# A change to a kernel

A Trainium2 kernel in raw Bass. Each change is traced through the code before it is run; then its result is given, and at the end why.

## The inputs

The reference program's inputs, by name, type and shape:

~~~text
L0_attn_x: float32 [1, 8192, 512]
L0_attn_in_proj_w: float32 [2, 2048, 512]
L0_attn_conv_w: float32 [2, 1024, 1, 4]
L0_attn_conv_b: float32 [2, 1024]
L0_attn_x_proj_w: float32 [2, 64, 1024]
L0_attn_dt_proj_w: float32 [2, 1024, 32]
L0_attn_dt_proj_b: float32 [2, 1024]
L0_attn_A_log: float32 [2, 1024, 16]
L0_attn_D: float32 [2, 1024]
L0_attn_out_proj_w: float32 [2, 512, 1024]
L0_ffn_ln_gamma: float32 [512]
L0_ffn_ln_beta: float32 [512]
L0_ffn_mu: float32 [512, 16, 16]
L0_ffn_scale: float32 [1]
L0_ffn_w1: float32 [16, 512, 128]
L0_ffn_b1: float32 [16, 128]
L0_ffn_w2: float32 [16, 128, 512]
L0_ffn_b2: float32 [16, 512]
~~~

## The kernel

This version passes the check below. Parts that the changes do not touch are left out, as marked.

~~~python
from contextlib import ExitStack
import concourse.bass as bass
from concourse import mybir
ALU = mybir.AluOpType
ACT = mybir.ActivationFunctionType
AX_X = mybir.AxisListType.X
F32 = mybir.dt.float32
P = 128
D_MODEL = 512
D_INNER = 1024
STATES = 16
TAPS = 4
RANK = 32
SEQ = 8192
LAYERS = 2
T = 512
J = T // P
NC = SEQ // T
KD = D_MODEL // P
NB = D_INNER // P
HB = NB // 2
GROUPS = 2 * STATES
SCANS = GROUPS * HB
XD = RANK + 2 * STATES
PAR = STATES + TAPS + 3
LN_EPS = 1e-5
NORM_EPS = 1e-12
EXPERTS = 16
SLOTS = 256
HID = 128
RING = 2
# ... lines 32 to 39 stand in the diff
PRODUCTS = {"delta": 1, "conv_half": KD, "conv": TAPS, "out": NB, "x_proj": NB, "delta_next": 1, "turn_c": 1, "gate": KD, "norm": 1}
# ... lines 41 to 51 stand in the diff
HEAD_EXP_AT = {51: ('exp', 1), 117: ('exp_next', 0)}
BFIRST_AT = 24
NORM_SLOTS = (10, 11, 13, 14, 20, 22, 25, 27, 28, 30, 31, 51, 52, 53, 56)
NORM_STEPS = [("sum", j) for j in range(J)] + [("mean", 0)] + [("square", j) for j in range(J)] + [("log", 0), ("rstd", 0)] + [
              ("scale", j) for j in range(J)]
NORM_AT = dict(zip(NORM_SLOTS, NORM_STEPS))
BIAS_AT = 22
# ... lines 59 to 67 stand in the diff
H_RING = 3
B_RING = 2
DEC_RING = 4
BU_RING = 3
def turn_tiles():
    order, carried = [[] for _ in range(SLOTS_BODY)], []
    for s in range(SLOTS_BODY):
        k, j = divmod(s - SUM_LAG, J)
        order[s].append(("state", (k - 1) % GROUPS, j))
        if k < 1:
            carried.append(order[s][-1])
        for hf in range(2):
            if s in Y_AT[hf]:
                order[s].append(("y", hf, Y_AT[hf].index(s)))
                if hf == 1:
# ... lines 83 to 89 stand in the diff
    room = [r + whole / (SLOTS_BODY - 3) for r in room]
    slot, left, end_of = 0, room[0], {}
    work, take = [[] for _ in range(SLOTS_BODY)], [[] for _ in range(2 * SLOTS_BODY)]
    for i, (kind, x, earliest) in enumerate(ORDER):
        if kind == "conv":
            earliest = max(earliest, end_of["conv_half", x] + CONV_LAG + TAKE_LATER.get(("conv_half", x), 0))
        if kind == "x_proj":
            earliest = end_of["conv", NB - 1] + TAKE_LATER.get(("conv", NB - 1), 0) + TAKE_LAG + SILU_LATER[1] + 4
        if kind in ("turn_c", "delta_next"):
            earliest = end_of["x_proj", 0] + XDBL_LAG + TAKE_LATER.get(("x_proj", 0), 0)
        slots = []
        for q in range(PRODUCTS[kind]):
            while left < WEIGHT.get(kind, 1.0) / 2 or slot < earliest:
                slot += 1
                left = min(left, 1.0) + room[slot]
            slots.append(slot)
            left -= WEIGHT.get(kind, 1.0)
        for at in sorted(set(slots)):
            lo = slots.index(at)
            work[at].append((kind, x, i, lo, lo + slots.count(at)))
        end = end_of[kind, x] = slots[-1]
        late = end + TAKE_LAG + TAKE_LATER.get((kind, x), 0)
        if kind == "conv_half":
            take[late - TAPS_LEAD].append(("taps", x, i))
        take[late].append((kind, x, i))
        if kind.startswith("delta") and x % 2 == 1:
            for q, part in enumerate(("exp", "ln")):
                take[late + 1 + q].append((part + kind[5:], x // 2, i))
        if kind == "conv" and x % HB == HB - 1:
            take[late + SILU_LATER[x // HB]].append(("silu_u", x // HB, i))
        if kind == "gate" and x % HB == HB - 1:
            take[late + SILU_LATER[2 + x // HB]].append(("silu_z", x // HB, i))
    return work, take, end_of
WORK, TAKE, END_OF = timetable()
def tiles(first, last, norms):
    kept = [i for i, (kind, _, _) in enumerate(ORDER)
# ... lines 126 to 140 stand in the diff
HALF_C = STATES // 2
C_AT = (108, 10)
class Turns:
    def __init__(self, order):
        self.order = order
        self.index = {t: i for i, t in enumerate(self.order)}
        self.by_dve, self.by_act, dve, act = {}, {}, 0, 0
        for t in self.order:
            self.by_dve[t], self.by_act[t] = dve, act
            if by_act(t):
                act += 1
            else:
                dve += 1
        self.n_dve, self.n_act = dve, act
        self.before, self.at_end = {}, [None] * TURNS
        for t in self.order:
            self.before[t], self.at_end[BANK[t]] = self.at_end[BANK[t]], t
# ... lines 158 to 170 stand in the diff
SUMS_FIRST = [op for op in SUMS if op not in SUMS_CARRIED]
EVERY = [tile for slot in TURN_AT for tile in slot]
# ... lines 173 to 178 stand in the diff
        self.layer = layer
        self.first, self.last = at_start and layer == 0, at_end and layer == LAYERS - 1
        self.enters, self.leaves = at_start and layer > 0, at_end and layer < LAYERS - 1
        self.layer_before = layer - self.enters
        self.layer_next = layer + self.leaves
        self.norms = norms
        self.place, self.n_tiles = tiles(self.first, self.last, norms)
        self.turns = FIRST_TURNS if self.first else END_TURNS if over else ALL_TURNS
        self.sums = SUMS_FIRST if self.first else SUMS_CARRIED if over else SUMS
    def has(self, what):
        return not (self.first and what in NOT_FIRST or self.last and what in NOT_LAST or what == "norm" and not self.norms)
def all_chunks(eng, run):
    for layer in range(LAYERS):
        start, end = layer * NC, layer * NC + NC - 1
        run(start, Kind(layer, at_start=True, norms=layer == 0))
        for G in range(start + 1, end):
            run(G, Kind(layer, norms=G + NORM_AHEAD < NC))
        run(end, Kind(layer, at_end=True))
PROJ_BASE = [PROJ_PROLOGUE]
all_chunks(None, lambda G, kind: PROJ_BASE.append(PROJ_BASE[G] + kind.n_tiles))
def proj_base(G, kind):
    return PROJ_BASE[G]
def turn_base(G, kind):
    return 0 if kind.first else G * TURN_TILES + (TURN_FIRST - TURN_TILES)
def dve_base(G, kind):
    return 0 if kind.first else G * ALL_TURNS.n_dve + (FIRST_TURNS.n_dve - ALL_TURNS.n_dve)
def act_base(G, kind):
    return 0 if kind.first else G * ALL_TURNS.n_act + (FIRST_TURNS.n_act - ALL_TURNS.n_act)
def sum_base(G, kind):
    return 0 if kind.first else G * len(SUMS) + (len(SUMS_FIRST) - len(SUMS))
def mamba_stack(nc, ctx, d, rstd, nmr):
# ... lines 210 to 220 left out
    neg_a = sb("neg_a", [P, STATES, NB])
# ... lines 222 to 224 left out
    ident = sb("ident_m", [P, P])
# ... lines 226 to 231 left out
    delta = sb("delta", [P, NB, T])
# ... lines 233 to 235 left out
    c_next = sb("c_next", [P, J, STATES])
    c_now = sb("c_now", [P, J, STATES])
# ... lines 238 to 240 left out
    h_last = sb("h_last", [P, GROUPS * HB])
    h_first = sb("h_first", [P, 2, STATES, HB])
    a_first = sb("a_first", [P, STATES, HB])
    b_first = sb("b_first", [P, STATES])
    prod = sb("prod", [P, 3, 2, HB * P])
    acc = sb("acc", [P, 2, J, HB * P])
# ... lines 247 to 292 left out
    turn_full = sem("turn_full")
    x_done = sem("x_done")
    v_done = sem("v_done")
    vsum_set = sem("vsum_set")
# ... lines 297 to 308 left out
    G_END = LAYERS * NC
# ... lines 310 to 313 left out
    def y_turned(G, kind, hf, b):
        if hf == 1:
            old = ("y", 0, b + 2) if b < 2 else ("y", 1, b - 2)
            behind = b < 2
        else:
            if b < 2 and kind.first:
                return None
            old, behind = ("y", 1, b + 2) if b < 2 else ("y", 0, b - 2), False
# ... lines 322 to 327 left out
    def _(sp):
# ... lines 329 to 335 left out
        def load_a(l):
            sp.dma_start(par[:, 0:STATES, :], d["par"][l, :, 0:STATES, :]).then_inc(a_weights_in, 16)
# ... lines 338 to 351 left out
        def load_x(dst, G, layer, done):
# ... lines 353 to 357 left out
            sp.dma_start(dst[:], d["xt"][bass.ds(G, 1)].rearrange("a p k t -> (a p) k t")).then_inc(done, 16)
# ... lines 359 to 361 left out
        def load_b(G, k):
            n = G * GROUPS + k
            sp.wait_ge(bu_set, G * PAIRS + (2 * (k - B_RING) + 2 + C_BU))
# ... lines 365 to 376 left out
        def load_u(G, kind, hf, b):
# ... lines 378 to 381 left out
            if free is not None:
                sp.wait_ge(turn_full, free)
            sp.dma_start(u_back[:, n % 2, :], d["u_rows"][X, :, hf * HB + b, :]).then_inc(uback_in[n % 2], 16)
        def body(G, kind, before_last=False):
# ... lines 386 to 436 left out
        for hf in range(2):
            store_u(0, hf)
        for layer in range(LAYERS):
            start, end = layer * NC, layer * NC + NC - 1
# ... lines 441 to 444 left out
            body(end, Kind(layer, at_end=True))
        for b in range(HB):
            load_u(G_END, Kind(LAYERS - 1, over=True), 1, b)
        sp.wait_ge(out_stored, 16 + LAYERS * NC * KD * 16)
    @block.tensor
    def _(pe):
        pe.wait_ge(ident_set, 2)
        def parts(out, operands, part, count):
            for n in range(*part):
                lhs, rhs = operands(n)
                mm = pe.matmul(out[0:lhs.shape[1], :], lhs, rhs, start=n == 0, stop=n == count - 1)
            if part[1] == count:
                mm.then_inc(proj_full, 1)
        def conv_half(out, X, layer, b, part):
# ... lines 459 to 465 left out
        def conv(out, X, b, part):
# ... lines 467 to 469 left out
        def x_proj(out, X, layer, part):
# ... lines 471 to 474 left out
        def gate(out, G, layer, b, part):
# ... lines 476 to 479 left out
        def out_proj(out, ydone, layer, o, part):
            if o == 0 and part[0] == 0:
                pe.wait_ge(out_weights_in, layer * 16 + 16)
                pe.wait_ge(x_done, ydone)
# ... lines 484 to 487 left out
        def turn_c(out, X):
            pe.wait_ge(xdbl_set, X + 1)
            for j in range(J):
                mm = pe.transpose(out[:, j * P:(j + 1) * P], xdbl[:, j * P:(j + 1) * P], ident[:])
            mm.then_inc(proj_full, 1)
# ... lines 493 to 499 left out
        def turn_bank(G, kind, tile):
            turns, dve, act = kind.turns, dve_base(G, kind), act_base(G, kind)
            user = turns.before[tile]
            if user is None and not kind.first:
                turns, dve, act = ALL_TURNS, dve - ALL_TURNS.n_dve, act - ALL_TURNS.n_act
                user = turns.at_end[BANK[tile]]
            if user is not None and by_act(user):
                pe.wait_ge(v_done, act + (turns.by_act[user] + 1 + C_PROD))
            if user is not None and not by_act(user):
                pe.wait_ge(x_done, dve + (turns.by_dve[user] + 1 + C_TURN))
            return turn[:, BANK[tile], :]
        def turn_states(out, G, k, j):
            if j == 0:
                pe.wait_ge(scanned, G * SLOTS_BODY + (HB * k + HB + C_SCAN))
# ... lines 514 to 527 stand in the diff
            what, x, j = tile
            out = turn_bank(G, kind, tile)
# ... lines 530 to 536 stand in the diff
            for j in range(J):
                mm = pe.transpose(out[:, j * P:(j + 1) * P], x_gate[:, j, k * P:(k + 1) * P], ident[:])
            mm.then_inc(proj_full, 1)
        def prologue_bank(n):
            if n >= RING:
                pe.wait_ge(proj_done, n + 1 - RING + C_PROJ)
            return proj[:, n % RING, :]
        X, n = 0, 0
        for k in range(KD):
            turn_rows(prologue_bank(n), 0, k)
            n += 1
        for b in range(NB):
            conv_half(prologue_bank(n), X, 0, b, (0, KD))
# ... lines 550 to 553 left out
        x_proj(prologue_bank(n), X, 0, (0, NB))
        n += 1
        turn_c(prologue_bank(n), X)
# ... lines 557 to 560 left out
        def body(G, kind):
            for s in range(SLOTS_BODY):
                for tile in TURN_AT[s]:
                    if tile in kind.turns.index:
                        turn_tile(G, kind, tile)
                for what, x, i, lo, hi in WORK[s]:
# ... lines 567 to 569 left out
                    if what == "delta":
                        delta_proj(out, G, kind.layer, x)
                    if what == "delta_next":
                        delta_proj(out, G + 1, kind.layer_next, x)
                    if what == "conv_half":
                        conv_half(out, G + 1, kind.layer_next, x, (lo, hi))
                    if what == "conv":
                        conv(out, G + 1, x, (lo, hi))
                    if what == "out":
                        ydone = dve_base(G, kind) + (kind.turns.by_dve["y", 1, HB - 1] + 1 + C_TURN)
                        out_proj(out, ydone, kind.layer_before, x, (lo, hi))
                    if what == "norm":
                        turn_rows(out, G + NORM_AHEAD, x)
                    if what == "x_proj":
                        x_proj(out, G + 1, kind.layer_next, (lo, hi))
                    if what == "turn_c":
                        turn_c(out, G + 1)
                    if what == "gate":
                        gate(out, G, kind.layer, x, (lo, hi))
        all_chunks(pe, body)
        end = Kind(LAYERS - 1, over=True)
        for tile in CARRIED:
            turn_tile(G_END, end, tile)
        done = proj_base(G_END - 1, end) + Kind(LAYERS - 1, at_end=True).n_tiles
        for o in range(KD):
            pe.wait_ge(proj_done, done + o + 1 - RING + C_PROJ)
            out_proj(proj[:, o % RING, :], dve_base(G_END, end) + END_TURNS.by_dve["y", 1, HB - 1] + 1 + C_TURN, LAYERS - 1, o, (0, NB))
    @block.scalar
    def _(act):
# ... lines 599 to 602 left out
        act.sem_inc(v_done, C_PROD)
# ... lines 604 to 608 left out
        def set_a(G, layer):
# ... lines 610 to 612 left out
            act.activation(neg_a[:], par[:, 0:STATES, :], ACT.Exp).then_inc(a_set, 1)
# ... lines 614 to 620 left out
        def set_d(G, kind, hf, b):
# ... lines 622 to 625 left out
            if free is not None:
                act.wait_ge(turn_full, free)
            act.activation(d_diag[:, n % 2, :], ident[:], ACT.Copy, scale=par[:, PAR - 1, hf * HB + b:hf * HB + b + 1]).then_inc(dd_set, 1)
# ... lines 629 to 634 left out
        def conv_half(src, freed, X, b):
# ... lines 636 to 642 left out
        def conv(src, X, b):
# ... lines 644 to 650 left out
        def x_proj(src, X):
# ... lines 652 to 656 left out
            act.dma_start(d["b_rows"][bass.ds(X, 1)].rearrange("a n t -> (a n) t"),
                          xdbl[RANK:RANK + STATES, :]).then_inc(b_stored, 16)
            act.dma_start(d["b_row_first"][X].rearrange("(n o) -> n o", o=1),
                          xdbl[RANK:RANK + STATES, 0:1]).then_inc(bfirst_stored, 16)
            act.copy(spare[:], src[:, 0:1]).then_inc(proj_done, 1)
        def turn_c(src, X):
            act.copy(c_next[:], src.rearrange("p (j r) -> p j r", j=J)[:, :, RANK + STATES:XD]).then_inc(proj_done, 1)
        def delta_parts(src, X, b):
            if b % HB == 0:
                act.wait_ge(bu_set, X * PAIRS + (b // HB * (PAIRS // 2) - PAIRS // 2 + C_BU))
            act.activation(w[:, b, :], src, ACT.Abs)
            act.activation(delta[:, b, :], src, ACT.Relu).then_inc(proj_done, 1)
        def softplus_exp(X, freed, pair):
            act.wait_ge(proj_done, freed)
            act.activation(w[:, 2 * pair:2 * pair + 2, :], w[:, 2 * pair:2 * pair + 2, :], ACT.Exp, scale=-1.0).then_inc(exp_set, 1)
        def softplus_ln(X, pair):
            act.wait_ge(exp_set, X * HB + (pair + 1))
            act.activation(w[:, 2 * pair:2 * pair + 2, :], w[:, 2 * pair:2 * pair + 2, :], ACT.Ln, bias=1.0).then_inc(softplus_set, 1)
        def gate(src, b):
# ... lines 676 to 685 left out
        def norm(X, what, j):
# ... lines 687 to 706 left out
            if what == "scale":
# ... lines 708 to 710 left out
                at = X * J + j
                ins = act.activation(x_gate[:, j, :], x_gate[:, j, :], ACT.Identity, scale=rstd[:, at:at + 1], bias=nmr[:, at:at + 1])
# ... lines 713 to 721 left out
        def decay_of(G, kind, k, b):
            hf, n = divmod(k, STATES)
# ... lines 724 to 727 left out
            act.activation(decay[:, (G * SLOTS_BODY + s) % DEC_RING, 1:T], delta[:, blk, 1:T], ACT.Exp,
                           scale=neg_a[:, n, blk:blk + 1]).then_inc(decay_set, 1)
        def head(G, p):
            k, pr = divmod(p, 2)
            hf, n = divmod(k, STATES)
            if p % (PAIRS // 2) == 0:
                act.wait_ge(hfirst_set, 2 * G + hf + 1)
            act.wait_ge(scanned, G * SLOTS_BODY + (2 * (p - BU_RING) + 2 + C_SCAN))
            act.copy(bu[:, (G * PAIRS + p) % BU_RING, :, 0], h_first[:, hf, n, 2 * pr:2 * pr + 2]).then_inc(head_set, 1)
        def first_exp(n):
            act.wait_ge(exponent_set, n + 1)
            act.activation(a_first[:], a_first[:], ACT.Exp).then_inc(afirst_set, 1)
        def product(G, kind, tile):
            _, k, j = tile
            q, n = k // 2, k % STATES
# ... lines 743 to 753 stand in the diff
            lo = part * HALF_C
            act.copy(c_now[:, :, lo:lo + HALF_C], c_next[:, :, lo:lo + HALF_C]).then_inc(c_set, 1)
        def save_last(G, k):
            act.wait_ge(scanned, G * SLOTS_BODY + (HB * k + HB + C_SCAN))
            act.copy(h_last[:, HB * k:HB * k + HB], h[:, (G * GROUPS + k) % H_RING, :, T - 1]).then_inc(hlast_set, 1)
        exp_tables()
        X, n = 0, 0
        clear_halo(0, C_PROJ)
        act.wait_ge(heads_zero, 1)
        def first_tile(n):
            act.wait_ge(proj_full, n + 1)
            return proj[:, n % RING, :]
        for slot in NORM_AT:
            norm(0, *NORM_AT[slot])
# ... lines 768 to 771 left out
        for b in range(NB):
            if b > 1:
                act.wait_ge(first_conv, b - 1)
            conv_half(first_tile(n), n + C_PROJ, X, b)
            n += 1
            for what, j in late[b * 2:b * 2 + 2]:
                norm(1, what, j)
# ... lines 779 to 782 left out
        for hf in range(2):
            act.wait_ge(first_conv, hf * HB + HB)
            silu_u(n + C_PROJ, hf)
        x_proj(first_tile(n), X)
        n += 1
        turn_c(first_tile(n), X)
# ... lines 789 to 795 left out
        for pair in range(HB // 2):
            softplus_exp(X, n + C_PROJ, pair)
            softplus_ln(X, pair)
        set_a(0, 0)
        def take_tiles(G, position, kind, now, behind):
            for what, x, i in TAKE[position]:
                if what.startswith("taps"):
                    if kind.has("conv_half"):
                        taps(kind.layer_next, x)
                    continue
                if not kind.has({"silu_u": "conv", "silu_z": "gate", "exp": "delta", "ln": "delta",
                                 "exp_next": "delta_next", "ln_next": "delta_next"}.get(what, what)):
                    continue
                place = kind.place[i] - (kind.n_tiles if behind else 0)
# ... lines 810 to 814 left out
                if what == "delta":
# ... lines 816 to 820 left out
                if what == "conv_half":
                    conv_half(src, freed, G + 1, x)
                if what == "conv":
                    conv(src, G + 1, x)
# ... lines 825 to 828 left out
                if what == "norm":
                    store_turned(src, G + NORM_AHEAD, x, freed + 1)
                if what == "x_proj":
                    x_proj(src, G + 1)
                if what == "turn_c":
                    turn_c(src, G + 1)
                if what == "delta_next":
# ... lines 836 to 840 left out
                if what == "gate":
                    gate(src, x)
                if what == "silu_z":
                    silu_z(freed + 1, x)
        def body(G, kind):
            if kind.enters:
                set_a(G, kind.layer)
            if kind.leaves:
                last_half = ORDER.index(("conv_half", NB - 1, 0))
                clear_halo(kind.layer + 1, proj_base(G - 1, Kind(kind.layer)) + (last_half + 1 + C_PROJ))
            for k in range(GROUPS):
                for b in range(HB):
# ... lines 853 to 857 left out
                    if s in HEAD_EXP_AT:
                        what, hf = HEAD_EXP_AT[s]
                        X = G + what.endswith("_next")
                        if X < G_END and X % NC > 0:
                            first_exp(heads_before(X, hf))
                    if b == 0 and k > 1:
                        save_last(G, k - 2)
                    if b == 0 and k < 2 and not kind.first:
                        save_last(G - 1, GROUPS + k - 2)
                    for tile in V_TAKE[s]:
                        if tile in kind.turns.index:
                            product(G, kind, tile)
# ... lines 870 to 882 stand in the diff
                        norm(G + NORM_AHEAD, *NORM_AT[s])
                    if not kind.first:
                        take_tiles(G - 1, SLOTS_BODY + s, Kind(kind.layer_before), (G, kind), True)
                    take_tiles(G, s, kind, (G, kind), False)
        all_chunks(act, body)
        last = Kind(LAYERS - 1, at_end=True)
        for position in range(SLOTS_BODY, 2 * SLOTS_BODY):
            take_tiles(G_END - 1, position, last, (G_END - 1, last), False)
        for tile in CARRIED:
            if by_act(tile):
                product(G_END, Kind(LAYERS - 1, over=True), tile)
        for b in range(HB):
            set_d(G_END, Kind(LAYERS - 1, over=True), 1, b)
        for o in range(KD):
            base = proj_base(G_END - 1, last) + last.n_tiles
            act.wait_ge(proj_full, base + o + 1)
            out_proj(proj[:, o % RING, :], base + o + 1 + C_PROJ, G_END - 1, o)
    @block.gpsimd
    def _(pool):
        pool.sem_inc(bu_set, C_BU)
        pool.sem_inc(w_set, C_W)
        pool.sem_inc(vsum_set, C_PROD)
# ... lines 905 to 913 left out
        pool.memset(ident[:], 0.0).then_inc(ident_set, 1)
        pool.wait_ge(ident_set, 1)
        pool.affine_select(out=ident[:], in_=ident[:], compare_op=ALU.not_equal, fill=1.0, base=0,
# ... lines 917 to 923 left out
        def sum_delta(X, pair):
            lo = 2 * pair
            pool.wait_ge(softplus_set, X * HB + (pair + 1))
            pool.tensor_tensor(delta[:, lo:lo + 2, :], delta[:, lo:lo + 2, :], w[:, lo:lo + 2, :], ALU.add).then_inc(delta_set, 1)
        def product(X, pair):
            lo = 2 * pair
            pool.wait_ge(delta_set, X * HB + (pair + 1))
            pool.wait_ge(u_set, X * 2 + (pair * 2 // HB + 1))
            pool.tensor_tensor(w[:, lo:lo + 2, :], delta[:, lo:lo + 2, :], u[:, lo:lo + 2, :], ALU.mult).then_inc(w_set, 2)
        def inputs(G, k, pr):
            hf, n = divmod(k, STATES)
            blk, s, g = hf * HB + 2 * pr, HB * k + 2 * pr, G * GROUPS + k
# ... lines 936 to 940 left out
            pool.tensor_tensor(bu[:, (G * PAIRS + s // 2) % BU_RING, :, 1:T], w[:, blk:blk + 2, 1:T],
                               b_rep[:, g % B_RING, 1:T].unsqueeze(1).to_broadcast([P, 2, T - 1]), ALU.mult).then_inc(bu_set, 1)
        def first_exponent(X, hf):
# ... lines 944 to 947 left out
            pool.tensor_tensor(a_first[:], neg_a[:, :, blks], delta[:, blks, 0].unsqueeze(1).to_broadcast([P, STATES, HB]),
                               ALU.mult).then_inc(exponent_set, 1)
        def first_state(X, hf):
# ... lines 951 to 953 left out
            if X > 0:
                pool.wait_ge(head_set, (X - 1) * PAIRS + (hf + 1) * (PAIRS // 2))
            pool.tensor_tensor(h_first[:, hf], w[:, blks, 0].unsqueeze(1).to_broadcast([P, STATES, HB]),
                               b_first[:].unsqueeze(2).to_broadcast([P, STATES, HB]), ALU.mult).then_inc(hfirst_set if fresh else first_step, 1)
            if not fresh:
                n = heads_before(X, hf)
                pool.wait_ge(afirst_set, n + 1)
                pool.wait_ge(hlast_set, (X - 1) * GROUPS + (hf + 1) * STATES + C_HS)
                pool.tensor_tensor(a_first[:], a_first[:], h_last[:, hf * STATES * HB:(hf + 1) * STATES * HB].rearrange("p (n b) -> p n b", b=HB),
                                   ALU.mult).then_inc(first_step, 1)
                pool.wait_ge(first_step, 2 * n + 2)
                pool.tensor_tensor(h_first[:, hf], h_first[:, hf], a_first[:], ALU.add).then_inc(hfirst_set, 1)
        def scaled(G, kind, tile, carried):
            turns, base = kind.turns, act_base(G, kind)
            if carried and tile not in CARRIED:
                turns, base = ALL_TURNS, base - ALL_TURNS.n_act
            return base + (turns.by_act[tile] + 1 + C_PROD)
        def add_pair(G, kind, op):
# ... lines 972 to 986 stand in the diff
        first_state(0, 0)
        def delta_w(G, what, pair):
            X = G + what.endswith("_next")
            if what.startswith("sum"):
                sum_delta(X, pair)
            else:
                product(X, pair)
        def body(G, kind):
            for p in range(PAIRS):
                what, pair = W_AT.get(p, ("", 0))
                if what and kind.has(what.replace("sum", "delta").replace("product", "delta")):
                    delta_w(G, what, pair)
                if p == BIAS_AT and kind.norms:
                    bias(G + NORM_AHEAD)
                if p in HEAD_AT:
                    what, hf = HEAD_AT[p]
                    X = G + what.endswith("_next")
                    if what.startswith("exponent") and X < G_END and X % NC > 0:
                        first_exponent(X, hf)
                    if what.startswith("state") and X < G_END:
                        first_state(X, hf)
# ... lines 1008 to 1024 stand in the diff
        dve.sem_inc(x_done, C_TURN)
        dve.wait_ge(zeros_set, 4)
        dve.memset(decay[:, :, 0:1], 0.0).then_inc(heads_zero, 1)
        def scan(G, kind, p):
            k, pr = divmod(p, 2)
            dve.wait_ge(decay_set, G * SLOTS_BODY + (2 * p + 2))
            dve.wait_ge(bu_set, G * PAIRS + (p + 1 + C_BU))
            dve.wait_ge(head_set, G * PAIRS + (p + 1))
            if pr == 0:
                dve.wait_ge(hlast_set, G * GROUPS + (k - H_RING + 1 + C_HS))
                old = "state", (k - H_RING) % GROUPS, J - 1
                if k >= H_RING or old in CARRIED and not kind.first:
                    dve.wait_ge(turn_full, turn_base(G, kind) + (kind.turns.index[old] + 1))
                elif not kind.first:
                    dve.wait_ge(turn_full, turn_base(G, kind) + (ALL_TURNS.index[old] + 1 - TURN_TILES))
            at = (G * SLOTS_BODY + 2 * p) % DEC_RING
            dve.tensor_tensor_scan(h[:, (G * GROUPS + k) % H_RING, 2 * pr:2 * pr + 2, :].rearrange("p b t -> p (b t)"),
                                   decay[:, at:at + 2, :].rearrange("p b t -> p (b t)"),
                                   bu[:, (G * PAIRS + p) % BU_RING, :, :].rearrange("p b t -> p (b t)"), 0.0,
                                   ALU.mult, ALU.add).then_inc(scanned, 2)
        def add_state(G, kind, k, j):
            tile = "state", k, j
            hf, n = divmod(k, STATES)
            i = kind.turns.index[tile]
            dve.wait_ge(turn_full, turn_base(G, kind) + (i + 1))
            scalar, src, out = c_now[:, j, n:n + 1], turn[:, BANK[tile], :], acc[:, hf, j, :]
            if k == 0 or k == HALF_C:
                dve.wait_ge(c_set, 2 * G + (k // HALF_C + 1))
            first, before = False, ("state", k - 1 - by_act(("state", k - 1, j)), j)
            if before[1] < hf * STATES:
                first = True
                old = "y", hf, HB - 1
                if hf == 1 and not kind.first:
                    dve.wait_ge(turn_full, turn_base(G, kind) + (kind.turns.index[old] + 1))
                if hf == 0 and not kind.first:
                    dve.wait_ge(turn_full, turn_base(G, kind) + (ALL_TURNS.index[old] + 1 - TURN_TILES))
            elif tile in CARRIED and before not in CARRIED:
                dve.wait_ge(x_done, dve_base(G, kind) + (ALL_TURNS.by_dve[before] + 1 + C_TURN - ALL_TURNS.n_dve))
            else:
                dve.wait_ge(x_done, dve_base(G, kind) + (kind.turns.by_dve[before] + 1 + C_TURN))
            if first:
                dve.tensor_scalar(out, src, scalar, None, ALU.mult).then_inc(x_done, 1)
            else:
                dve.scalar_tensor_tensor(out, src, scalar, out, ALU.mult, ALU.add).then_inc(x_done, 1)
        def gate_y(G, kind, tile):
            _, hf, b = tile
            i = kind.turns.index[tile]
            blk = hf * HB + b
            dve.wait_ge(turn_full, turn_base(G, kind) + (i + 1))
            dve.wait_ge(z_set, (G - (tile in CARRIED)) * 2 + (hf + 1 + C_Z))
            dve.tensor_tensor(zy[:, blk, :], turn[:, BANK[tile], :], zy[:, blk, :], ALU.mult).then_inc(x_done, 1)
        def body(G, kind):
            for s in range(SLOTS_BODY):
                if s % 2 == 0:
                    scan(G, kind, s // 2)
                for tile in TURN_AT[s]:
                    what, x, at = tile
                    if tile in kind.turns.index and what == "state" and not by_act(tile):
                        add_state(G, kind, x, at)
                    if tile in kind.turns.index and what == "y":
                        gate_y(G, kind, tile)
        dve.wait_ge(conv_weights_in, 32)
        for b in range(NB):
            dve.wait_ge(convin_set, b + 1 + C_XC)
            weight = [par[:, STATES + k, b:b + 1] for k in range(TAPS + 1)]
            dve.tensor_scalar(u[:, b, :], conv_in[:, b % 2, 0:T], weight[0], weight[TAPS], ALU.mult, ALU.add).then_inc(tap_set, 1)
            for k in range(1, TAPS):
                dve.wait_ge(tap_set, b * (TAPS - 1) + k)
                ins = dve.scalar_tensor_tensor(u[:, b, :], conv_in[:, b % 2, k:k + T], weight[k], u[:, b, :], ALU.mult, ALU.add)
# ... lines 1094 to 1098 left out
            if tile[0] == "state" and not by_act(tile):
# ... lines 1100 to 1118 left out
def build_identity(pool, ident, ident_set):
    pool.memset(ident[:], 0.0).then_inc(ident_set, 1)
# ... lines 1121 to 1135 left out
def moe_logits(nc, ctx, d, ident, rstd, shift, logits, run_top):
# ... lines 1137 to 1217 left out
    def _(dve):
        dve.wait_ge(munorm_ps, 1)
        dve.tensor_scalar(mu_norm[:], tl[:, 0, 0, :], TINY, None, ALU.max).then_inc(munorm_set, 1)
        def step(i, s, live):
# ... lines 1222 to 1228 left out
            if live[0]:
                dve.wait_ge(x_in[i % 3], i // 3 * 16 + 16)
                dve.wait_ge(m_in[s], i // 2 * 16 + 16)
                for j in range(J):
                    at = i * J + j
# ... lines 1234 to 1341 left out
    def _(pe):
        pe.wait_ge(const_set, 1)
        pe.wait_ge(sq_set, 1)
        for k in range(KD):
            mm = pe.matmul(tl[:, 0, 0, :], ones[:], mu_sq[:, k, :], start=k == 0, stop=k == KD - 1)
        mm.then_inc(munorm_ps, 1)
        pe.wait_ge(ident_set, 2)
        def squares(c, j):
# ... lines 1350 to 1353 left out
            for k in range(KD):
                mm = pe.matmul(ssq[:, j, :], xsq[:, c % 2, k, j * P:(j + 1) * P], ones[:], start=k == 0, stop=k == KD - 1)
            if j == J - 1:
                mm.then_inc(ssq_set, 1)
        def step(i, s, live):
# ... lines 1359 to 1361 left out
            for k in range(KD):
                if live[2]:
# ... lines 1364 to 1366 left out
                    for j in range(J):
                        mm = pe.transpose(tb[:, n % 3, j * P:(j + 1) * P], xh[:, s, j, k * P:(k + 1) * P], ident[:])
                    mm.then_inc(tb_set, 1)
                if live[3]:
                    squares(c - 1, k)
            if live[2]:
# ... lines 1373 to 1377 left out
                for j in range(J):
                    for k in range(KD):
                        mm = pe.matmul(tl[:, s, j, :], xnt[:, s, k, j * P:(j + 1) * P], mu[:, k, :], start=k == 0, stop=k == KD - 1)
                mm.then_inc(tl_set, 1)
        pipelined(pe, 3, step)
def moe_dispatch(nc, ctx, d, ident, logits, run_top, slot_out, den_sq, x1, x1_in):
# ... lines 1384 to 1405 left out
    sums = ps("sums", [P, 2, D_MODEL])
# ... lines 1407 to 1415 left out
    diff_set, e_set, summed, first_summed, e_added, den_set, rden_set = (
        sem(n) for n in ("diff_set", "e_set", "summed", "first_summed", "e_added", "den_set", "rden_set"))
# ... lines 1418 to 1423 left out
    def _(pool):
# ... lines 1425 to 1428 left out
        for c in range(NC):
            pool.wait_ge(e_added, c + 1)
            pool.wait_ge(e_set, c + 1)
            pool.tensor_tensor(e_sum[:], e_sum[:], e[:, c % 3], ALU.add).then_inc(e_added, 1)
        pool.wait_ge(e_added, NC + 1)
        pool.tensor_tensor(e_sum[:, 0:2], e_sum[:, 0:2], e_sum[:, 2:4], ALU.add).then_inc(e_added, 1)
    @block.sync
    def _(sp):
        for c in range(NC):
            if c > 1:
                sp.wait_ge(summed, c - 1)
# ... lines 1440 to 1457 left out
    def _(dve):
# ... lines 1459 to 1473 left out
        for c in range(NC):
            if c > 2:
                dve.wait_ge(summed, c - 2)
# ... lines 1477 to 1486 left out
        for h in range(2):
            if h == 0:
                dve.wait_ge(first_summed, 1)
            else:
                dve.wait_ge(summed, NC)
            dve.tensor_scalar(slot_in[:, h, :], sums[:, h, :], rden[:, h:h + 1], None, ALU.mult).then_inc(slot_set, 1)
# ... lines 1493 to 1499 left out
        for h in range(2):
            dve.wait_ge(out_ps, h + 1)
            dve.tensor_tensor(slot_out[:, h, :], sums[:, h, :], slot_out[:, h, :], ALU.add).then_inc(out_set, 1)
        dve.wait_ge(out_set, 2)
    @block.scalar
    def _(act):
        act.preload_act_table_set("natural_log_exp_and_others")
        for c in range(NC):
# ... lines 1508 to 1510 left out
            for j in range(J):
                at = c * J + j
# ... lines 1513 to 1528 left out
    def _(pe):
        pe.wait_ge(top_step, 2)
        for h in range(2):
            mm = pe.transpose(turn[:, h, 0:P], top[:, h * P:(h + 1) * P], ident[:])
        mm.then_inc(top_turned, 1)
# ... lines 1534 to 1539 left out
        for h in range(2):
            mm = pe.transpose(turn[:, h, P:2 * P], top_b[:, h, :], ident[:])
        mm.then_inc(toprep_ps, 1)
# ... lines 1543 to 1545 left out
        for c in range(NC - 1):
            pe.wait_ge(e_set, c + 1)
            pe.wait_ge(xh_in[c % 2], c // 2 * 16 + 16)
            for j in range(J):
                for h in range(2):
                    mm = sum_of(c, j, h)
            mm.then_inc(summed, 1)
        pe.wait_ge(e_added, NC + 2)
        for h in range(2):
            for j in range(2):
                mm = pe.matmul(hid[:, 3, h:h + 1], e_sum[:, j, h * P:(h + 1) * P], ones[:], start=j == 0, stop=j == 1)
        mm.then_inc(den_set, 1)
# ... lines 1558 to 1560 left out
        def turn_slots(h):
            pe.wait_ge(slot_set, h + 1)
            for k in range(KD):
                mm = pe.transpose(turn[:, h, k * P:(k + 1) * P], slot_in[:, h, k * P:(k + 1) * P], ident[:])
            mm.then_inc(slot_turned, 1)
        for j in range(J):
            mm = sum_of(c, j, 0)
        mm.then_inc(first_summed, 1)
        for j in range(J):
            mm = sum_of(c, j, 1)
            if j == 1:
                turn_slots(0)
        mm.then_inc(summed, 1)
        def first_layer(n):
# ... lines 1575 to 1582 left out
            for k in range(KD):
                mm = pe.matmul(hid[:, n % 4, 0:P], w1[:, k, n, :], slot_t[:, k, n // half * P:(n // half + 1) * P],
                               start=k == 0, stop=k == KD - 1)
            mm.then_inc(hid_ps, 1)
        def second_layer(n):
            pe.wait_ge(hid_set, n + 1)
            mm = pe.matmul(sums[:, n // half, :], hidden[:, n, :], w2[:, n, :], start=n % half == 0, stop=n % half == half - 1)
            if n % half == half - 1:
                mm.then_inc(out_ps, 1)
# ... lines 1592 to 1602 left out
def moe_combine(nc, ctx, d, ident, e, slot_out, den_sq, shift, x1, x1_in):
# ... lines 1604 to 1608 left out
    var, log, mul, add = (sb(n, [P, 2, J]) for n in ("var", "log", "mul", "add"))
# ... lines 1610 to 1617 left out
    H = J // 2
# ... lines 1619 to 1629 left out
    def _(dve):
        def variance(n):
            c, hf = divmod(n, 2)
            js, at = slice(hf * H, hf * H + H), c * J + hf * H
# ... lines 1634 to 1646 left out
            dve.tensor_tensor(var[:, c % 2, js], mv[:, js, 1], den_sq[:, at:at + H], ALU.add).then_inc(var_set, 1)
        def scaled(n):
            c, hf = divmod(n, 2)
            js, at = slice(hf * H, hf * H + H), c * J + hf * H
# ... lines 1651 to 1653 left out
            dve.scalar_tensor_tensor(add[:, c % 2, js], mv[:, js, 0], -1.0, mul[:, c % 2, js], ALU.mult, ALU.mult).then_inc(mean_set, 1)
# ... lines 1655 to 1664 left out
            dve.tensor_tensor(add[:, c % 2, js], add[:, c % 2, js], shift[:, at:at + H], ALU.add).then_inc(add_set, 1)
# ... lines 1666 to 1706 left out
    def _(pe):
        def turn_e(c):
            if c > 0:
                pe.wait_ge(et_set, c)
            for j in range(J):
                for h in range(2):
                    mm = pe.transpose(turn[:, h, j * P:(j + 1) * P], e[:, c * J + j, h * P:(h + 1) * P], ident[:])
            mm.then_inc(turned, 1)
        def mix_half(c, hf):
# ... lines 1716 to 1720 left out
            for j in range(H):
                for h in range(2):
                    mm = pe.matmul(mix[:, n % 3, j, :], et[:, c % 2, h, (hf * H + j) * P:(hf * H + j + 1) * P], slot_out[:, h, :],
                                   start=h == 0, stop=h == 1)
            mm.then_inc(mixed, 1)
# ... lines 1726 to 1732 left out
def build(nc, x, in_w, par, x_w, dt_w, out_w, mu, gamma_t, beta_t, scale, w1, b1, w2, b2, out):
# ... lines 1734 to 1739 left out
    with ExitStack() as whole:
# ... lines 1741 to 1746 left out
        ident = kept("ident_k", [P, P])
# ... lines 1748 to 1760 left out
def kernel(**inputs):
# ... lines 1762 to 1789 left out
    for name, v in arrays.items():
        v = _np.ascontiguousarray(v)
        ins[f"in_{name}_dram"] = v
        args.append(nc.dram_tensor(f"in_{name}_dram", v.shape, _mybir.dt.from_np(v.dtype), kind="ExternalInput").ap())
    args.append(nc.dram_tensor("out_0_dram", (SEQ, D_MODEL), F32, kind="ExternalOutput").ap())
# ... lines 1795 to 1797 left out
~~~

## The check

Each version is built for the chip and then run in the instruction-level simulator with its race detector on. The run must end, and the outputs must be finite and agree with the reference within bounds. A version can fail by a data race, a semaphore race, a deadlock, NaN or inf, wrong values, a read of memory that it has not written, or a refusal by the build. The simulator fills memory that was never written with NaN and refuses most reads of bytes that still belong to an earlier tile. The race detector takes semaphore waits and drains, with what follows from them, as order. Queue order serves between TensorE's matmuls and transposes, except in the row-tile case below; on another engine it does not order a compute instruction's write after an earlier compute instruction's read, whatever the distance. It also counts as data races, when nothing orders them, two engines on one PSUM bank and 32-partition quadrant, reads included; two matmuls from different row tiles of one tiling mode into one bank and quadrant; and two Pool instructions in which different Q7 cores both read or both write the same 16 partitions, the cores being counted from each operand's start partition. A wait on an engine's compute instruction covers its earlier compute instructions. Most reads of SBUF or PSUM bytes last written under another tensor's name are refused, padding included.

## Change 1, to the kernel above

~~~diff
--- before.py
+++ after.py
@@ -32,8 +32,8 @@
 ORDER = [('conv_half', 0, 0), ('conv_half', 1, 0), ('delta', 4, 0), ('conv', 0, 8), ('conv_half', 2, 0), ('delta',
          5, 0), ('conv', 1, 0), ('conv_half', 3, 0), ('delta', 6, 0), ('conv', 2, 0), ('delta', 7, 0), ('conv_half',
          4, 0), ('conv', 3, 0), ('conv_half', 5, 0), ('conv', 4, 0), ('conv_half', 6, 0), ('conv', 5, 0),
-         ('conv_half', 7, 0), ('conv', 6, 0), ('conv', 7, 0), ('norm', 0, 0), ('norm', 1, 0), ('out', 0, 0),
-         ('out', 1, 0), ('x_proj', 0, 0), ('norm', 2, 0), ('turn_c', 0, 0), ('delta_next', 0, 0),
+         ('conv_half', 7, 0), ('conv', 6, 0), ('conv', 7, 0), ('out', 0, 0), ('norm', 0, 0), ('out', 1, 0),
+         ('x_proj', 0, 0), ('norm', 1, 0), ('turn_c', 0, 0), ('delta_next', 0, 0), ('norm', 2, 0),
          ('delta_next', 1, 0), ('norm', 3, 0), ('out', 2, 0), ('delta_next', 2, 0), ('delta_next', 3, 4), ('out', 3, 0), ('gate', 0,
          4), ('gate', 1, 0), ('gate', 2, 0), ('gate', 3, 0), ('gate', 4, 0), ('gate', 5, 0), ('gate', 6, 0),
          ('gate', 7, 0)]
@@ -41,11 +41,10 @@
 SLOTS_BODY = GROUPS * HB
 PAIRS = SLOTS_BODY // 2
 TAKE_LAG, TAPS_LEAD, XDBL_LAG, CONV_LAG, PROD_LAG = 3, 2, 3, 3, 2
-TAKE_LATER = {('conv_half', 1): -1, ('conv_half', 2): -1, ('norm', 1): -1, ('out', 0): 1, ('gate', 0): 1, ('gate', 2): 2, ('turn_c', 0): -1, ('conv', 5): -1,
+TAKE_LATER = {('conv_half', 1): -1, ('conv_half', 2): -1, ('out', 0): 1, ('norm', 0): 1, ('gate', 0): 1, ('gate', 2): 2, ('turn_c', 0): -1, ('conv', 5): -1,
               ('delta', 5): -1}
-SILU_LATER = (6, 6, 4, 4)
-V_SUM_AT = (10, 10, 10, 10, 10, 10, 10, 9, 9, 9, 10, 10, 10, 10, 10, 9)
-JOIN_AT = (41, 72)
+SILU_LATER = (2, 2, 0, 0)
+V_SUM_AT = 9
 W_AT = {13: ('sum', 2), 16: ('product', 2), 20: ('sum', 3), 23: ('product', 3), 46: ('sum_next', 0), 49:
         ('product_next', 0), 52: ('sum_next', 1), 56: ('product_next', 1)}
 HEAD_AT = {24: ('exponent', 1), 28: ('state', 1), 54: ('exponent_next', 0), 60: ('state_next', 0)}
@@ -59,9 +58,9 @@
 NORM_AHEAD = 2
 NOT_FIRST = ("out",)
 NOT_LAST = ("conv_half", "conv", "x_proj", "delta_next", "turn_c")
-Y_AT = ((116, 118, 122, 124), (20, 28, 36, 44))
-DIAG_AT = {106: (0, 0), 110: (0, 1), 119: (0, 2), 121: (0, 3), 12: (1, 0), 17: (1, 1), 26: (1, 2), 34: (1, 3)}
-U_LOAD_AT = {25: [(0, 0)], 26: [(0, 1)], 30: [(0, 2)], 31: [(0, 3)], 3: [(1, 0)], 4: [(1, 1)], 7: [(1, 2)], 9: [(1, 3)]}
+Y_AT = ((116, 118, 121, 124), (16, 24, 32, 40))
+DIAG_AT = {104: (0, 0), 108: (0, 1), 119: (0, 2), 122: (0, 3), 9: (1, 0), 13: (1, 1), 22: (1, 2), 30: (1, 3)}
+U_LOAD_AT = {25: [(0, 0)], 26: [(0, 1)], 30: [(0, 2)], 31: [(0, 3)], 2: [(1, 0)], 3: [(1, 1)], 6: [(1, 2)], 8: [(1, 3)]}
 U_STORE_AT = {12: 0, 18: 1}
 TURNS = 2
 SUM_LAG = 1
@@ -83,7 +82,7 @@
                     carried.append(order[s][-1])
     return order, carried
 TURN_AT, CARRIED = turn_tiles()
-WEIGHT = {"x_proj": 1.1, "delta": 1.25, "delta_next": 1.25, "turn_c": 0.5, "norm": 0.5, "state": 0.55, "y": 1.6}
+WEIGHT = {"x_proj": 1.1, "delta": 1.25, "delta_next": 1.25, "turn_c": 0.5, "norm": 0.5, "state": 0.55, "y": 1.9}
 def timetable():
     room = [-sum(WEIGHT[tile[0]] for tile in tiles_at) for tiles_at in TURN_AT]
     whole = sum(PRODUCTS[kind] * WEIGHT.get(kind, 1.0) for kind, _, _ in ORDER) - sum(room)
@@ -126,15 +125,15 @@
             if not (first and kind in NOT_FIRST or last and kind in NOT_LAST or kind == "norm" and not norms)]
     return {i: n for n, i in enumerate(kept)}, len(kept)
 PROJ_PROLOGUE = NB + 1 + 1 + HB + NORM_AHEAD * KD
-V_AT = (0, 3)
+V_AT = (3, 0)
 HALF_Q = STATES // 2
-V_BUFFER = (0, 1, 2, 1, 2, 1, 2, 1, 2, 1, 0, 1, 0, 1, 0, 1)
+SPARE = 2
+V_BUFFER = tuple(q // HALF_Q if q % HALF_Q == 0 else SPARE for q in range(GROUPS // 2))
 def by_act(tile):
     return tile[0] == "state" and tile[2] == V_AT[tile[1] % 2]
 def emptied_before(q):
-    old = max(o for o in range(-len(V_BUFFER), q) if V_BUFFER[o] == V_BUFFER[q])
-    pair = old % len(V_BUFFER)
-    return ("join", pair // HALF_Q) if pair % HALF_Q == 0 else ("pair", pair), old < 0
+    old = q - 1 if (q - 1) % HALF_Q else q - 2
+    return "pair", old % (GROUPS // 2)
 V_TAKE = [[] for _ in range(SLOTS_BODY)]
 for slot, tiles_at in enumerate(TURN_AT):
     V_TAKE[min(slot + PROD_LAG, SLOTS_BODY - 1)].extend(tile for tile in tiles_at if by_act(tile))
@@ -158,13 +157,11 @@
 def sums():
     at, carried = [[] for _ in range(PAIRS)], []
     for q in range(GROUPS // 2):
-        mine = [(4 * q + V_SUM_AT[q], ("pair", q))] if q % HALF_Q else []
-        if q % HALF_Q == HALF_Q - 1:
-            mine.append((JOIN_AT[q // HALF_Q], ("join", q // HALF_Q)))
-        for p, op in mine:
-            at[p % PAIRS].append(op)
+        if q % HALF_Q:
+            p = 4 * q + V_SUM_AT
+            at[p % PAIRS].append(("pair", q))
             if p >= PAIRS:
-                carried.append(op)
+                carried.append(("pair", q))
     return at, carried
 SUM_AT, SUMS_CARRIED = sums()
 SUMS = [op for at in SUM_AT for op in at]
@@ -173,6 +170,7 @@
 BANK = {tile: i % TURNS for i, tile in enumerate(EVERY)}
 ALL_TURNS, FIRST_TURNS, END_TURNS = Turns(EVERY), Turns([tile for tile in EVERY if tile not in CARRIED]), Turns(CARRIED)
 TURN_TILES, TURN_FIRST = len(ALL_TURNS.order), len(FIRST_TURNS.order)
+LAST_Q = (HALF_Q - 1, 2 * HALF_Q - 1)
 C_SCAN, C_HS, C_BU, C_XC, C_Z, C_Y, C_W, C_PROJ, C_TURN, C_PROD, C_DEC = 8, H_RING, PAIRS, NB, 2, NB, NB, 8, 8, 8, SLOTS_BODY
 class Kind:
     def __init__(self, layer, at_start=False, at_end=False, over=False, norms=False):
@@ -514,14 +512,19 @@
             for b in range(HB):
                 mm = pe.transpose(out[:, b * P:(b + 1) * P], h[:, (G * GROUPS + k) % H_RING, b, j * P:(j + 1) * P], ident[:])
             mm.then_inc(turn_full, 1)
-        def turn_y(out, joined, X, hf, b):
+        def turn_y(out, added, summed, X, hf, b):
             n = y_number(X, hf, b)
             pe.wait_ge(dd_set, n + 1)
             pe.wait_ge(uback_in[n % 2], (n // 2 + 1) * 16)
             pe.matmul(out, d_diag[:, n % 2, :], u_back[:, n % 2, :], start=True, stop=False)
-            pe.wait_ge(vsum_set, joined)
+            pe.wait_ge(x_done, summed)
             for j in range(J):
-                mm = pe.matmul(out[:, j * P:(j + 1) * P], acc[:, hf, j, b * P:(b + 1) * P], ident[:], start=False, stop=j == J - 1,
+                pe.matmul(out[:, j * P:(j + 1) * P], acc[:, hf, j, b * P:(b + 1) * P], ident[:], start=False, stop=False,
+                          is_transpose=True)
+            pe.wait_ge(vsum_set, added)
+            for odd in range(2):
+                j = V_AT[odd]
+                mm = pe.matmul(out[:, j * P:(j + 1) * P], prod[:, hf, odd, b * P:(b + 1) * P], ident[:], start=False, stop=odd == 1,
                                is_transpose=True)
             mm.then_inc(turn_full, 1)
         def turn_tile(G, kind, tile):
@@ -530,7 +533,9 @@
             if what == "state":
                 turn_states(out, G - (tile in CARRIED), x, j)
             if what == "y":
-                turn_y(out, sum_base(G, kind) + (kind.sums.index(("join", x)) + 1 + C_PROD), G - x, x, j)
+                added = sum_base(G, kind) + (kind.sums.index(("pair", LAST_Q[x])) + 1 + C_PROD)
+                summed = dve_base(G, kind) + (kind.turns.by_dve["state", x * STATES + STATES - 1, J - 1] + 1 + C_TURN)
+                turn_y(out, added, summed, G - x, x, j)
         def turn_rows(out, X, k):
             if k == 0:
                 pe.wait_ge(rows_normed, X + 1)
@@ -743,11 +748,12 @@
             act.wait_ge(turn_full, turn_base(G, kind) + (kind.turns.index[tile] + 1))
             if k == 0 or k == HALF_C:
                 act.wait_ge(c_set, 2 * G + (k // HALF_C + 1))
-            emptied, in_last = emptied_before(q)
-            if k % 2 == 0 and not (kind.first and in_last):
-                behind = in_last and emptied not in SUMS_CARRIED
-                at = SUMS.index(emptied) - len(SUMS) if behind else kind.sums.index(emptied)
-                act.wait_ge(vsum_set, sum_base(G, kind) + (at + 1 + C_PROD))
+            if k % 2 == 0 and q % HALF_Q == 0 and not kind.first:
+                old = "y", q // HALF_Q, HB - 1
+                behind = TURN_TILES if q == 0 else 0
+                act.wait_ge(turn_full, turn_base(G, kind) + (ALL_TURNS.index[old] + 1 - behind))
+            if k % 2 == 0 and q % HALF_Q and not (kind.first and q == 1):
+                act.wait_ge(vsum_set, sum_base(G, kind) + (kind.sums.index(emptied_before(q)) + 1 + C_PROD))
             act.activation(prod[:, V_BUFFER[q], k % 2, :], turn[:, BANK[tile], :], ACT.Copy,
                            scale=c_now[:, j, n:n + 1]).then_inc(v_done, 1)
         def take_c(part):
@@ -870,13 +876,13 @@
                     if s in DIAG_AT and (DIAG_AT[s][0] == 0 or not kind.first):
                         set_d(G, kind, *DIAG_AT[s])
                     if s == C_AT[1] and not kind.first:
-                        act.wait_ge(x_done, dve_base(G, kind) + (kind.turns.by_dve["state", GROUPS - 1, 2] + 1 + C_TURN))
-                        act.wait_ge(v_done, act_base(G, kind) + (kind.turns.by_act["state", GROUPS - 1, 3] + 1 + C_PROD))
+                        act.wait_ge(x_done, dve_base(G, kind) + (kind.turns.by_dve["state", GROUPS - 1, 3] + 1 + C_TURN))
+                        act.wait_ge(v_done, act_base(G, kind) + (kind.turns.by_act["state", GROUPS - 1, 0] + 1 + C_PROD))
                         take_c(1)
                     if s == C_AT[0] and not kind.last:
-                        last = "state", STATES + HALF_C - 1, 2
+                        last = "state", STATES + HALF_C - 1, 3
                         act.wait_ge(x_done, dve_base(G, kind) + (kind.turns.by_dve[last] + 1 + C_TURN))
-                        act.wait_ge(v_done, act_base(G, kind) + (kind.turns.by_act["state", last[1], 3] + 1 + C_PROD))
+                        act.wait_ge(v_done, act_base(G, kind) + (kind.turns.by_act["state", last[1], 0] + 1 + C_PROD))
                         act.wait_ge(proj_done, proj_base(G, kind) + (kind.place[ORDER.index(("turn_c", 0, 0))] + 1 + C_PROJ))
                         take_c(0)
                     if kind.norms and s in NORM_AT:
@@ -972,15 +978,8 @@
             q, done = op[1], sum_base(G, kind) + kind.sums.index(op) + C_PROD
             pool.wait_ge(vsum_set, done)
             pool.wait_ge(v_done, scaled(G, kind, ("state", 2 * q + 1, V_AT[1]), op in SUMS_CARRIED))
-            total = prod[:, V_BUFFER[q - q % HALF_Q]]
-            pool.tensor_tensor(total, total, prod[:, V_BUFFER[q]], ALU.add).then_inc(vsum_set, 1)
-        def join(G, kind, op):
-            hf, done = op[1], sum_base(G, kind) + kind.sums.index(op) + C_PROD
-            pool.wait_ge(vsum_set, done)
-            last = "state", hf * STATES + STATES - 1, 2
-            pool.wait_ge(x_done, dve_base(G, kind) + (kind.turns.by_dve[last] + 1 + C_TURN))
-            both = acc[:, hf, V_AT[0]:V_AT[1] + 1:V_AT[1] - V_AT[0], :]
-            pool.tensor_tensor(both, both, prod[:, V_BUFFER[hf * HALF_Q]], ALU.add).then_inc(vsum_set, 1)
+            total = prod[:, q // HALF_Q]
+            pool.tensor_tensor(total, total, prod[:, SPARE], ALU.add).then_inc(vsum_set, 1)
         for pair in range(HB // 2):
             sum_delta(0, pair)
             product(0, pair)
@@ -1008,17 +1007,12 @@
                 k, pr = divmod(p, 2)
                 inputs(G, k, pr)
                 for op in SUM_AT[p]:
-                    if op in kind.sums and op[0] == "pair":
+                    if op in kind.sums:
                         add_pair(G, kind, op)
-                    if op in kind.sums and op[0] == "join":
-                        join(G, kind, op)
         all_chunks(pool, body)
         end = Kind(LAYERS - 1, over=True)
         for op in SUMS_CARRIED:
-            if op[0] == "pair":
-                add_pair(G_END, end, op)
-            else:
-                join(G_END, end, op)
+            add_pair(G_END, end, op)
     @block.vector
     def _(dve):
         dve.sem_inc(scanned, C_SCAN)
~~~

### Trace

1. Hunks in order.
   - `ORDER` moves `norm` tiles after `out` 0 and between later tiles (two proj banks, proj_full, proj_done).
   - `TAKE_LATER`, `SILU_LATER`, `V_SUM_AT` change take slots and Pool sum slots; `JOIN_AT` goes.
   - `Y_AT`, `DIAG_AT`, `U_LOAD_AT` move y tiles and their operands; the y weight becomes 1.9.
   - `V_AT` becomes (3, 0); `V_BUFFER` uses prod[0], prod[1] as totals and prod[2] as the only spare.
   - `sums()` drops joins; `LAST_Q` = (7, 15).
   - `turn_y` waits for x_done and vsum_set, and transposes prod as well as acc.
   - `product` waits on turn_full or vsum_set; `take_c` waits swap j 2/3 for 3/0; Pool's `join` is removed.

2. Does the sum still contain every term? With V_AT = (3, 0), Activation takes j=3 of even k and j=0 of odd k. `add_state` steps back over Activation's tile: k=1, j=3 gets before = -1, so it overwrites acc; k=16, j=0 gets before = 14 < 16, so it overwrites; k=2, j=0 gets 0; k=31, j=3 gets 29. acc j=1, 2 hold all states. prod[hf, 0] holds even k and goes to columns j=3; prod[hf, 1] holds odd k and goes to j=0, by `j = V_AT[odd]`. The sum is complete.

3. Do two fp32 transposes with start=False add? The first matmul of the bank has start=True and writes all 512 columns. The Trainium skill's PSUM page limits the never-accumulates rule to 1- and 2-byte transposes; these are fp32, as the earlier acc transposes were. Operands are [128,128] SBUF slices into PSUM, legal for TensorE.

4. The removed join carried the wait on x_done for acc. `summed` replaces it: by_dve["state", 15, 3] or ["state", 31, 3]. Those j=3 tiles of odd k belong to Vector and are its last of the half, so a wait covers acc j=0..2 too. `added` covers pair 7 or 15, hence every earlier Pool add; those waited v_done of state 2q+1, j=0, which covers Activation's writes into the total.

5. Can prod be overwritten too early? q=0 waits turn_full for ("y", 0, 3) of the previous chunk (`behind = TURN_TILES`); q=8 waits ("y", 1, 3), slot 40 of this chunk, long before k=16 is taken (slot 74). For the spare: q=1 waits pair 15, q=2 pair 1, q=9 pair 7, q=15 pair 14. Pair slots are p = 4q+9, so pairs 14 and 15 fall at p = 1 and 5 of the next body. SUMS is [14, 15, 1..7, 9..13]: index 0 for q=15 and index 1 for q=1 lie in the current body. The odd k write follows its even partner's wait (slots 8q+10, 8q+11). The first chunk skips q=1, where the spare was never used. Both reuse edges are closed.

6. Does the single spare deadlock? Activation at slot 8q+18 waits for pair q, which Pool issues at p = 4q+9. Pool blocks in between at listed places, which need the timetable. whole = 149.3 + 70.4 + 15.2 = 234.9, so a plain slot has room 234.9/125 - 0.55 = 1.329 and a y slot -0.571. Running the loop gives ends: delta 5 at 13, conv 1 at 18, delta 7 at 27, conv 3 at 35, conv 4 at 42, conv 7 at 57, out 0 at 63, norm 0 at 64, out 1 at 69, x_proj 76, norm 1 77, turn_c 79, delta_next 0 79, norm 2 79, delta_next 1 80, norm 3 81, out 2 86, delta_next 3 88, out 3 94, gates from 95.
   - sum 2 at p=13 needs ln at 13+3-1+2 = 17; pair 1 is awaited at slot 26.
   - sum 3 at p=20 needs ln at 32; pair 3 is awaited at 42.
   - state at p=28 needs exp at slot 51; pair 5 (p=29) is awaited at 58.
   - sum_next 0 at p=46 needs ln at 85; pair 10 is awaited at 98.
   - sum_next 1 at p=52 needs ln at 93; pair 11 at 106.
   - state_next at p=60 needs exp at slot 117; pair 13 (p=61) at 122.
   All these come earlier in Activation's order. The waits in `inputs` are left out; by the bu ring of 3, p = 4q+9 needs scan 4q+6, hence decays to slot 8q+13, before 8q+18.

7. Is the take order the tile order? Takes: conv_half 0..1 at 5, 7; delta 4 9; conv 0 12; conv_half 2 14; delta 5 15; ... conv 5 50; conv_half 7 54; conv 6 57; conv 7 60; out 0 67; norm 0 68; out 1 72; x_proj 79; norm 1 80; turn_c 81; delta_next 0 and norm 2 82; delta_next 1 83; norm 3 84; out 2 89; 90; 91; out 3 97. Monotone, ties in ORDER order.

8. The crowded place is slots 79 to 81 with two proj banks. norm 2 at TensorE slot 79 needs turn_c taken at Activation slot 81, whose slot has no product. Slot 82's product needs the turn of slot 80, issued before delta_next 1's work. Slot 83's product needs the turn of slot 81, after delta_next 1, whose bank is freed at 82. No cycle forms.

9. Do the moved y tiles find their inputs? y 1 0 at slot 16 needs state 31 (slot 4), pair 15 (p=5), diagonal at 9. Diagonal (1,2) at 22 waits y at 16, (1,3) at 30 waits y at 24; (0,2) at 119 waits y at 116; (0,3) at 122 waits y at 118, before y at 124. y at 121 reuses the bank of the slot 120 state, taken at 122 by a product preceding that slot's `set_d`. The loads (1,2) and (1,3) wait y 1 0 and y 1 1; their loop lines are left out, but keys 6 and 8 read as k give slots 24 and 32.

10. out 0 begins at slot 58, after y 1 3 at 40, so its x_done wait is satisfiable. norm 0 at 64 follows the last scale at 56. turn_c is taken at 81, before `take_c(0)` at 108. `take_c` waits on state 23 and state 31 at j=3 (Vector) and j=0 (Activation), the last readers. x_proj at 70 follows silu_u at 62. Silu bodies are left out; the printed calls wait on tiles already taken.

11. Tail: SUMS_CARRIED is [14, 15], END_TURNS holds state 30 j=3 and state 31 plus the y tiles. Product (30, 3) waits pair 14; pair 14 waits state 29 j=0 through `scaled`'s ALL_TURNS branch, already done. The final y tiles find `LAST_Q[1]` = 15 in the carried sums.

12. Forecast: no fault is found. The riskiest new access is TensorE reading prod[:, hf] while Activation will refill it; `act.wait_ge(turn_full, ... ALL_TURNS.index[old] + 1 - behind)` closes it, and the tighter spare is closed by `emptied_before`. Left-out waits are the remaining doubt. A pass is expected.

Verdict before the run: it passes the check (chance of passing: 86 in 100).

### Result

The version deadlocked.

~~~text
DeadlockException: Deadlock detected!
simulate(): machine quiescent with 11 timeline(s) still parked — deadlock:
  Core 0: PE waits for ACT, ACT waits for PE.
  Core 0: PE is stuck at I-4951 (Matmult, kernel.py:453): proj_done (Sem124) is 88 and must be >= 89. ACT I-36761 (TensorCopy, kernel.py:688) would add 1, but comes 2 instructions after I-36758, where ACT is stuck; 1191 more instructions would add to it.
  Core 0: ACT is stuck at I-36758 (Activation, kernel.py:757): turn_full (Sem141) is 196 and must be >= 197. PE I-4957 (Matmult, kernel.py:513) would add 1, but comes 5 instructions after I-4951, where PE is stuck; 4155 more instructions would add to it.
  Core 0: SP is stuck at I-231 (DMACopy, kernel.py:366): bu_set (Sem139) is 165 and must be >= 166. PL I-61646 (TensorTensor, kernel.py:947) would add 1, but PL is stuck at it; 1946 more instructions would add to it.
  Core 0: PL is stuck at I-61646 (TensorTensor, kernel.py:947): scanned (Sem140) is 204 and must be >= 206. DVE I-70322 (TensorScalarPtr, kernel.py:1035) would add 2, but comes 7 instructions after I-70312, where DVE is stuck; 1949 more instructions would add to it.
  Core 0: DVE is stuck at I-70312 (EventSemaphore, just before kernel.py:1062): turn_full (Sem141) is 196 and must be >= 198. PE I-4957 (Matmult, kernel.py:513) would add 1, but comes 5 instruction
~~~

## Trying a fix

PE needs proj_done 89, ACT turn_full 197. Chunk 0 starts after 22 prologue tiles and keeps 38, so chunk 1's `out` 0, `norm` 0, `out` 1 are tiles 80, 81, 82. Tile 82 needs tile 80 taken: 82+1-2+8 = 89. By `timetable()`, `out` 0 ends at slot 63 and `out` 1 starts at 64. `('out', 0): 1` puts the take at 67, behind the product of state (15, 0), turned at slot 65: turn 127+65+4+1 = 197. PE reaches that turn only after `out` 1 starts. The new `ORDER` makes `out` 1 reuse `out` 0's bank, and V_AT (3, 0) adds that product. `out` 0 must be taken by slot 66. Dropping its delay does this and keeps the order; the other printed bank pairs show no such product between.

~~~diff
--- before.py
+++ after.py
@@ -42,5 +42,5 @@
 PAIRS = SLOTS_BODY // 2
 TAKE_LAG, TAPS_LEAD, XDBL_LAG, CONV_LAG, PROD_LAG = 3, 2, 3, 3, 2
-TAKE_LATER = {('conv_half', 1): -1, ('conv_half', 2): -1, ('out', 0): 1, ('norm', 0): 1, ('gate', 0): 1, ('gate', 2): 2, ('turn_c', 0): -1, ('conv', 5): -1,
+TAKE_LATER = {('conv_half', 1): -1, ('conv_half', 2): -1, ('norm', 0): 1, ('gate', 0): 1, ('gate', 2): 2, ('turn_c', 0): -1, ('conv', 5): -1,
               ('delta', 5): -1}
 SILU_LATER = (2, 2, 0, 0)
~~~

Activation takes `out` 0 at slot 66, where its product needs only the turn of slot 64, issued before `out` 1 starts. Takes stay in tile order: `conv` 7 at 60, `out` 0 at 66, `norm` 0 at 68. No weight or `earliest` used by `timetable()` changes, so the TensorE slots stand. Chunks without `norm` or `out` leave no such cycle either. The remaining risk is a race or wait in left-out lines that the deadlock hid; a pass is likely. Chance of passing: 82 in 100.

The patched version passed the check.

The run confirms the cure in the simulator, with no second fault behind the deadlock; it was not run on a chip. Only the spare slot before the take of `out` 0 goes, which the kernel before the change also had; no line of the change is taken back. Putting `norm` 0 ahead of `out` 0 in `ORDER` would also part the pair, untried, but would undo part of the reordering.

## Why change 1 failed

The rule comes from the code: RING is 2, so `n + 1 - RING + C_PROJ` lets projection tile n start only after tile n-2 is taken. The printed lines with it are those of the prologue and the tail; the wait in the body is left out, and the 89 in the message is what the same formula gives for tile 82. That take, and each wait ahead of it in Activation's order, must not need a turn that TensorE issues after tile n starts.

The kernel before had the same `('out', 0): 1`, but there norm 0 and norm 1 stood ahead of out 0, so in a chunk with `norm` tiles out 1 waited for norm 1. Its `V_AT = (0, 3)` also left state 15, j=0 to Vector.

A chip would hang too: the Trainium skill's debugging page names unsatisfiable semaphore waits as a cause. Not run.

The trace in hindsight. Step 8 went wrong by selection: "The crowded place is slots 79 to 81 with two proj banks." It assumed that no other place was tight, and the forecast of a pass in step 12 rests on that. Step 7 checked only that the takes are "Monotone", which says nothing of a bank wait.

The numbers were already on the page. Step 6 has out 0 end at 63, norm 0 at 64 and out 1 at 69; eight products at about 1.33 a slot put out 1's start near 64. Step 7 has "out 0 67". Step 5 has the product slots "8q+10, 8q+11", which for q = 7 are 66 and 67. Setting out 1's bank wait against the take at 67, and that slot's product against its turn two slots earlier, would have shown the cycle. The patched version takes out 0 at 66. The product there needs not only the turn of slot 64, as the try says, but also pair 6 through `vsum_set`; Pool adds that pair at p = 33, and in the deadlocked run Pool had already got past it.

Step 10 asked of out 0 only whether its `x_done` wait can be met, not who waits for its bank.

To carry over. When a change reorders tiles in a ring of R banks or moves the other work of the producer or the consumer, check for every tile n that the take of tile n-R, and each wait ahead of it in the consumer's order, needs nothing that the producer issues from the start of tile n on.
